# A change to a kernel

A Trainium2 kernel in raw Bass. Each change is traced through the code before it is run; then its result is given, and at the end why.

## The inputs

From the reference program:

~~~python
kernel_name = 'mk_seq_preln_d2_jaxref_r8_997d31'
~~~

The reference program's inputs, by name, type and shape:

~~~text
L0_attn_x: float32 [1, 2048, 256]
L0_attn_Wq: float32 [16, 256, 16]
L0_attn_bq: float32 [16, 16]
L0_attn_Wk: float32 [16, 256, 16]
L0_attn_bk: float32 [16, 16]
L0_attn_Wv: float32 [16, 256, 16]
L0_attn_bv: float32 [16, 16]
L0_attn_Wo: float32 [256, 256]
L0_attn_bo: float32 [256]
L0_ffn_gate_weight: float32 [32, 256]
L0_ffn_gate_up_proj: float32 [32, 192, 256]
L0_ffn_down_proj: float32 [32, 256, 96]
L0_ffn_merge_groups: int32 [32]
L0_ffn_dominant_experts: int32 [8]
L1_attn_Wq: float32 [256, 256]
L1_attn_bq: float32 [256]
L1_attn_Wk: float32 [256, 256]
L1_attn_bk: float32 [256]
L1_attn_Wv: float32 [256, 256]
L1_attn_bv: float32 [256]
L1_attn_Wo: float32 [256, 256]
L1_attn_bo: float32 [256]
L1_ffn_gate_w: float32 [256, 8]
L1_ffn_w1: float32 [8, 256, 128]
L1_ffn_b1: float32 [8, 128]
L1_ffn_w2: float32 [8, 128, 256]
L1_ffn_b2: float32 [8, 256]
L1_ffn_shared_w1: float32 [256, 256]
L1_ffn_shared_b1: float32 [256]
L1_ffn_shared_w2: float32 [256, 256]
L1_ffn_shared_b2: float32 [256]
~~~

## The kernel

This version passes the check below. Parts that the changes do not touch are left out, as marked.

~~~python
from contextlib import ExitStack
import concourse.bass as bass
from concourse import mybir
F32 = mybir.dt.float32
BF16 = mybir.dt.bfloat16
I32 = mybir.dt.int32
U32 = mybir.dt.uint32
ALU = mybir.AluOpType
ACT = mybir.ActivationFunctionType
AX = mybir.AxisListType
P = 128
T = 2048
D = 256
KD = D // P
NT = T // P
TB = 512
NB = T // TB
TPB = TB // P
H = 16
HD = D // H
G = 4
NG = H // G
EPS = 1e-5
NEG = -3.0e38
ONES_PAIR = 1.0019378662109375
R_SLOPE = 0
R_POS = 6
R_QK = 12
R_MAX = R_QK + 6 * HD
KA = R_MAX
KB = R_MAX + 3
Q_PARTS = (0, 0, 0, 1, 1, 2)
K_PARTS = (0, 1, 2, 0, 1, 0)
E0 = 32
G0 = 8
I0 = 96
M0 = G0 * I0 // P
E1 = 8
H1 = 128
M1 = E1 + 2
MMAX = max(M0, M1)
ACC_BANKS = (0, 1)
TR_BANK = 2
SIDE_BANK = 3
HID_BANKS = (4, 5, 6, 7)
O_BANK = 4
A_BANKS = (5, 6, 7)
def pass_a_items():
    blocks = []
    for b in range(NB):
        items = []
        for i in range(TPB * b, TPB * b + TPB):
            keys = (i + 1) * P
            for c in range(keys // TB):
                items += [(i, h, 1, c * TB, TB) for h in range(G)]
            w = keys % TB
            if w:
                n = min(G, TB // w)
                items += [(i, h, n, keys - w, w) for h in range(0, G, n)]
        blocks.append(items)
    return blocks
def pass_b_units():
    return [(b, j, TB - max(0, j - TPB * b) * P) for b in range(NB) for j in range(TPB * (b + 1))]
STACK_DMAS = 18
UNITS = pass_b_units()
NU = len(UNITS)
A_BLOCKS = pass_a_items()
A_STEPS = [s for b in range(NB) for s in [("max", it) for it in A_BLOCKS[b]] + [("row", b)]]
NA = len(A_STEPS)
assert NA % len(A_BANKS) == 0 and NU % 2 == 0
NSTEP = NG * NA
NBLK = NG * NB
ROWS_NS = 6500
OUT_NS = 2000
# ... lines 75 to 77 left out
    def step_ready(n):
        grp, kind = n // NA, A_STEPS[n % NA][0]
        if grp >= 2 and len(pv_end) < (grp - 1) * NU:
            return None
        if kind == "row":
            return step_end[n - 1] + 400
        return step_end[n - 3] + 100 if n >= 3 else 0.0
# ... lines 85 to 91 left out
        blk = k // NU * NB + b
# ... lines 93 to 126 left out
SCHEDULE, _ = schedule()
def side_order():
    order, waiting = [], None
    for event in SCHEDULE:
        if event[0] == "values":
            if waiting is not None:
                order.append(waiting)
                waiting = None
            k = event[1]
            b, j, _ = UNITS[k % NU]
            if j == TPB * (b + 1) - 1:
                waiting = ("output", k // NU * NB + b)
        elif event[0] == "step":
            order.append(event)
            if waiting is not None:
                order.append(waiting)
                waiting = None
    order.append(waiting)
    return order
SIDE_ORDER = side_order()
ACC_ORDER = [("out", p) for p in range(4)]
for _b in range(NB):
    ACC_ORDER += [("out", p) for p in (2 * _b + 4, 2 * _b + 5) if p < NT // 2]
    ACC_ORDER += [("down", 2 * _b), ("down", 2 * _b + 1)]
def two_layers(nc, x, wq0, bq0, wk0, bk0, wv0, bv0, wo0, bo0, router0, gate_up0, down0, merge0, dominant0,
               wq1, bq1, wk1, bk1, wv1, bv1, wo1, bo1, router1, w1, b1, w2, b2, sw1, sb1, sw2, sb2,
               slope_parts, expert_of_row, out):
    with ExitStack() as ctx:
        def sb(name, shape, dt=F32):
            return ctx.enter_context(nc.sbuf_tensor(name, shape, dt))
        def sem(name):
            return ctx.enter_context(nc.semaphore(name))
        def sems(name, n):
            return [sem(f"{name}{i}") for i in range(n)]
        psum = ctx.enter_context(nc.psum_tensor("psum", [P, 8, TB], F32))
        xs = sb("xs", [P, NT, D])
        xT = sb("xT", [P, KD, T])
        yT = xT
# ... lines 165 to 175 left out
        w_attn = sb("w_attn", [P, 4, KD, D])
        w_mix = sb("w_mix", [P, 5120])
        gate_w = w_mix[:, 0:KD * G0 * I0].rearrange("p (k c) -> p k c", k=KD)
        up_w = w_mix[:, 1536:1536 + KD * G0 * I0].rearrange("p (k c) -> p k c", k=KD)
        down_w = w_mix[:, 3072:3072 + M0 * D].rearrange("p (m c) -> p m c", m=M0)
        w1_s = w_mix[:, 0:KD * E1 * H1].rearrange("p (k e c) -> p k e c", k=KD, e=E1)
        sw1_s = w_mix[:, 2048:2048 + KD * D].rearrange("p (k c) -> p k c", k=KD)
        w2_s = w_mix[:, 2560:2560 + M1 * D].rearrange("p (m c) -> p m c", m=M1)
        area = sb("area", [P, 2560])
        xn = area[:, 0:2 * TPB * D].rearrange("p (s q c) -> p s q c", s=2, q=TPB)
        y_n = area[:, 0:2 * TB].rearrange("p (s c) -> p s c", s=2)
        o_t = area[:, 1024:1024 + TB]
        mt = area[0:G * TPB, 1536:1536 + 2 * P].rearrange("p (s c) -> p s c", s=2)
        mr = area[0:G * TPB, 1792:1792 + 2 * P].rearrange("p (s c) -> p s c", s=2)
        mrow = area[0:G * TPB, 2048:2048 + 3 * P].bitcast(BF16).rearrange("p (s r c) -> p s r c", s=2, r=3)
        stats = sb("stats", [P, TPB, 6])
        mv = sb("mv", [P, TPB, 2])
        lnt = sb("lnt", [P, 4, TPB])
        rstd = sb("rstd", [P, TPB])
        ident = sb("ident", [P, P])
# ... lines 196 to 208 left out
        erow = sb("erow", [3 * E1, 1])
        slope_c = sb("slope_c", [3 * H, 1])
        spread0 = sb("spread0", [3 * E0, G0 * I0], BF16)
        spread1 = sb("spread1", [3 * E1, E1 * H1], BF16)
        iota8 = sb("iota8", [P, TPB, E1])
        qk_r = sb("qk_r", [P, 2, TB])
        mx = sb("mx", [P, G, NT, NB])
        nmax = sb("nmax", [P, G, TPB])
        o_r = sb("o_r", [P, TB // 32])
        o_n = sb("o_n", [P, TB])
        rt = sb("rt", [P, 6, TPB, E0])
        rmax = sb("rmax", [P, TPB, 8])
        ridx = sb("ridx", [P, TPB, 8], U32)
# ... lines 222 to 232 left out
        q_parts = nc.dram_tensor("q_parts", [3, NG, NB, G, HD, TB], BF16, kind="Internal").ap()
        k_parts = nc.dram_tensor("k_parts", [3, D, T], BF16, kind="Internal").ap()
        slopes_q = nc.dram_tensor("slopes_q", [2, 3, H, TB], BF16, kind="Internal").ap()
        slopes_k = nc.dram_tensor("slopes_k", [2, 3, H, T], BF16, kind="Internal").ap()
        positions = nc.dram_tensor("positions", [2, T], BF16, kind="Internal").ap()
# ... lines 238 to 250 left out
        ln_tr = sems("ln_tr", 4)
        ln_xT = sems("ln_xT", 4)
# ... lines 253 to 264 left out
        at_exp = sems("at_exp", 2)
        at_pv = sems("at_pv", 2)
        at_ofree = sems("at_ofree", 2)
        at_dve = sems("at_dve", 2)
        at_yn = sems("at_yn", 2)
        at_y = [sems(f"at_y{l}_", 2) for l in range(2)]
        a_mm = sems("a_mm", 2)
        a_max = sems("a_max", 2)
# ... lines 273 to 277 left out
        x_add = sems("x_add", 2)
# ... lines 279 to 290 left out
        SMALL = 19
        MIX_DMAS = 3 * G0 + sum(I0 * g % P + I0 > P for g in range(G0))
        CONST_POOL_1, CONST_POOL = 9, 15
        CONST_DVE_1, CONST_DVE = 3, 7
        A_W = ((wq0, wk0, wv0, wo0), (wq1, wk1, wv1, wo1))
        SIDE = (2 + M0, 3 + E1)
        GATE_ITEMS = (2, 3)
        block = ctx.enter_context(nc.Block())
        @block.sync
        def _(sp):
            xv = x.rearrange("a (i p) c -> p (a i) c", p=P)
            for b in range(NB):
                sp.dma_start(xs[:, b * TPB:(b + 1) * TPB, :], xv[:, b * TPB:(b + 1) * TPB, :]).then_inc(x_in[b], 16)
            def load_attn(l):
                for n, w in enumerate(A_W[l]):
                    sp.dma_start(w_attn[:, n, :, :], w.rearrange("(k p) c -> p k c", p=P)).then_inc(wattn_in[l], 16)
# ... lines 307 to 374 left out
            def store_max(l, blk):
                grp, b = blk // NB, blk % NB
                sp.wait_ge(a_split[l], blk + 1)
                for r in range(3):
                    dst = q_stack[R_MAX + r:R_MAX + r + 1, grp % 2, b, :, :].rearrange("a h c -> a (h c)")
                    sp.dma_start(dst, mrow[:, b % 2, r, :]).then_inc(a_row[l][b % 2], 16)
            def store_y(l, blk):
                grp, b = blk // NB, blk % NB
                r0 = 64 * (grp % 2)
                sp.wait_ge(at_yn[l], blk + 1)
                sp.dma_start(yT[r0:r0 + 64, grp // 2, b * TB:(b + 1) * TB], y_n[0:P:2, b % 2, :]).then_inc(at_y[l][b % 2], 16)
# ... lines 386 to 424 left out
        def _(pool):
# ... lines 426 to 440 left out
            def later_constants(b):
                if b == 0:
                    pool.iota(iota8[:, :, :], pattern=[[0, TPB], [1, E1]], base=0, channel_multiplier=0,
                              allow_small_or_imprecise_dtypes=True).then_inc(const_pool, 1)
                    pool.memset(v_stage[:, :, :, :, :, :], 1.0).then_inc(const_pool, 1)
                elif b == 1:
                    pool.memset(k_stack[96:P, :, :, :].rearrange("p s h t -> p (s h t)").bitcast(F32), ONES_PAIR).then_inc(const_pool, 1)
                elif b == 2:
                    pool.iota(iota_g, pattern=[[1, G0], [0, I0]], base=0, channel_multiplier=0,
                              allow_small_or_imprecise_dtypes=True).then_inc(const_pool, 1)
                    pool.wait_ge(const_pool, CONST_POOL_1 + 4)
                    pool.iota(iota_e, pattern=[[1, E1], [0, H1]], base=0, channel_multiplier=0,
                              allow_small_or_imprecise_dtypes=True).then_inc(const_pool, 1)
                else:
                    pool.memset(o_n[:, :], 0.0).then_inc(const_pool, 1)
            def add_row(n, row, b, after, value):
                pool.wait_ge(after, value)
                xv = xs[:, b * TPB:(b + 1) * TPB, :]
                pool.tensor_tensor(xv, xv, brow[:, row:row + 1, :].broadcast_to([P, TPB, D]), ALU.add).then_inc(xb_done[n], 1)
            def stage_v(l, grp):
                pool.tensor_copy(v_stage[:, grp % 2, :, :, :, 0],
                                 v_all[:, :, grp * G * HD:(grp + 1) * G * HD].rearrange("p i (h d) -> p i h d", d=HD)).then_inc(at_vst[l], 1)
            def split_max(l, n):
# ... lines 464 to 466 left out
                base = 4 * blk
                pool.wait_ge(a_max[l], n + 1)
                if blk >= 2:
                    pool.wait_ge(a_row[l][s], 48 * (blk // 2))
                pool.tensor_tensor(mrow[:, s, 0, :], mt[:, s, :], zeros[0:G * TPB, :], ALU.add).then_inc(a_cut[l], 1)
                pool.wait_ge(a_cut[l], base + 1)
                pool.tensor_tensor(mr[:, s, :], mt[:, s, :], mrow[:, s, 0, :], ALU.subtract).then_inc(a_cut[l], 1)
                pool.wait_ge(a_cut[l], base + 2)
                pool.tensor_tensor(mrow[:, s, 1, :], mr[:, s, :], zeros[0:G * TPB, :], ALU.add).then_inc(a_cut[l], 1)
                pool.wait_ge(a_cut[l], base + 3)
                pool.tensor_tensor(mr[:, s, :], mr[:, s, :], mrow[:, s, 1, :], ALU.subtract).then_inc(a_cut[l], 1)
                pool.wait_ge(a_cut[l], base + 4)
                pool.tensor_tensor(mrow[:, s, 2, :], mr[:, s, :], zeros[0:G * TPB, :], ALU.add).then_inc(a_split[l], 1)
            for l in range(2):
                if l == 0:
                    pool.wait_ge(small_in, 16 * SMALL)
                for b in range(NB):
                    add_row(l, 2 * l + 1, b, ln_xn[2 * l], TPB * (b + 1))
                    for n in range(4 * b, 4 * b + 4):
                        pool.wait_ge(pj_cut[l], n + 1)
                        pool.tensor_tensor(qk_p[:, n % 4, 2, :], qk_r[:, n % 2, :], qk_p[:, n % 4, 1, :], ALU.subtract).then_inc(pj_parts[l], 1)
                    if l == 0:
                        pool.wait_ge(pj_parts[0], 4 * (b + 1))
                        later_constants(b)
                        pool.wait_ge(const_pool, CONST_POOL_1 + (2, 3, 5, 6)[b])
                pool.wait_ge(pj_v[l], NT)
                stage_v(l, 0)
                stage_v(l, 1)
                for what, n in SIDE_ORDER:
                    if what == "output":
                        grp = n // NB + 2
                        if n % NB == NB - 1 and grp < NG:
                            pool.wait_ge(at_pv[l], (grp - 1) * NU)
                            stage_v(l, grp)
                    elif A_STEPS[n % NA][0] == "row":
# ... lines 502 to 506 left out
        def _(act):
            def ln_block(n, b):
                act.wait_ge(ln_var[n], b + 1)
                act.activation(lnt[:, 1, :], lnt[:, 0, :], ACT.Sqrt).then_inc(ln_root[n], 1)
            def ln_evac(n, b):
                for k in range(KD):
                    act.wait_ge(ln_tr[n], KD * b + k + 1)
                    act.activation(xT[:, k, b * TB:(b + 1) * TB], psum[:, TR_BANK, :], ACT.Copy).then_inc(ln_xT[n], 1)
            def project(l, b):
                for n in range(4):
                    which, m = n // 2, n % 2
                    count = 4 * b + n
                    bank = psum[:, HID_BANKS[n], :]
                    bias = (bcol4 if which == 0 else bcol)[:, l, which, m:m + 1]
                    scale = 0.25 if which == 0 else 1.0
                    act.wait_ge(pj_mm[l], count + 1)
                    if count >= 2:
                        act.wait_ge(pj_dve[l], count - 1)
                    if count >= 4:
                        act.wait_ge(pj_out[l][n], 16 * (2, 2, 1, 1)[n] * b)
                    act.activation(qk_p[:, count % 4, 0, :], bank, ACT.Identity, bias=bias, scale=scale).then_inc(pj_act[l], 1)
                    act.activation(qk_f[:, count % 2, :], bank, ACT.Identity, bias=bias, scale=scale).then_inc(pj_act[l], 1)
            for l in range(2):
                ln_block(2 * l, 0)
                ln_block(2 * l, 1)
                ln_evac(2 * l, 0)
                if l == 0:
                    act.wait_ge(const_dve, CONST_DVE_1)
                for b in range(NB):
                    if b + 1 < NB:
                        ln_evac(2 * l, b + 1)
                    if b + 2 < NB:
                        ln_block(2 * l, b + 2)
                    project(l, b)
                for k in range(NG * NU):
                    w = UNITS[k % NU][2]
                    for hh in range(2):
                        act.wait_ge(at_score[l], 2 * k + hh + 1)
                        if hh == 0 and k >= 2:
                            act.wait_ge(at_pv[l], k - 1)
                        act.activation(probs[:, (2 * k + hh) % 4, :, 0:w], psum[:, 2 * hh:2 * hh + 2, 0:w], ACT.Exp).then_inc(at_exp[l], 1)
                def hidden_rows(b):
                    if l == 0:
                        for m in range(M0):
                            n = M0 * b + m
                            act.wait_ge(hid_mm[0], n + 1)
                            if n >= 2:
                                act.wait_ge(hid_up[0], n - 1)
                            act.activation(act_out[:, n % 2, :], psum[:, HID_BANKS[2 * (n % 2)], :], ACT.Silu).then_inc(hid_act[0], 1)
                    else:
                        for m in range(M1):
# ... lines 558 to 567 left out
                def route(b):
                    if l == 0:
                        act.wait_ge(side_free[0], GATE_ITEMS[0] * b + 1)
                        act.activation(rt[:, 1, :, :], rt[:, 0, :, :], ACT.Exp).then_inc(r_exp[l], 1)
                    else:
                        act.wait_ge(r_soft[1], b + 1)
                        act.activation(rsmall[:, 1, :], rsmall[:, 0, :], ACT.Exp).then_inc(r_exp[l], 1)
# ... lines 575 to 578 left out
                    if b + 1 < NB:
                        ln_block(2 * l + 1, b + 1)
                    hidden_rows(b)
                    if b + 1 < NB:
                        ln_evac(2 * l + 1, b + 1)
                        route(b + 1)
        @block.tensor
        def _(pe):
            def transpose_rows(n, b):
                pe.wait_ge(ln_xn[n], TPB * (b + 1))
                for k in range(KD):
                    item = KD * b + k
                    if item:
                        pe.wait_ge(ln_xT[n], item)
                    for q in range(TPB):
                        last = pe.transpose(psum[:, TR_BANK, q * P:(q + 1) * P], xn[:, b % 2, q, k * P:(k + 1) * P], ident[:, :])
                    last.then_inc(ln_tr[n], 1)
            def project(l, b):
                if b == 0:
                    pe.wait_ge(wattn_in[l], 64)
                pe.wait_ge(ln_xT[2 * l], KD * (b + 1))
                for n in range(4):
                    which, m = n // 2, n % 2
                    if b:
                        pe.wait_ge(pj_act[l], 2 * (4 * (b - 1) + n + 1))
                    for k in range(KD):
                        last = pe.matmul(psum[:, HID_BANKS[n], :], w_attn[:, which, k, m * P:(m + 1) * P], xT[:, k, b * TB:(b + 1) * TB],
                                         start=(k == 0), stop=(k == KD - 1))
                    last.then_inc(pj_mm[l], 1)
            def project_values(l):
                for n in range(NT // 2):
                    if n < 4:
                        pe.wait_ge(pj_act[l], 2 * (4 * (NB - 1) + n + 1))
                    else:
                        pe.wait_ge(pj_v[l], 2 * (n - 4) + 2)
                    for q in range(2):
                        i = 2 * n + q
                        for k in range(KD):
                            last = pe.matmul(psum[:, HID_BANKS[n % 4], q * D:(q + 1) * D], xT[:, k, i * P:(i + 1) * P], w_attn[:, 2, k, :],
                                             start=(k == 0), stop=(k == KD - 1))
                    last.then_inc(pj_mm[l], 1)
            def step_mm(l, n):
                grp, (kind, what) = n // NA, A_STEPS[n % NA]
                slot = psum[:, A_BANKS[n % 3], :]
                par = grp % 2
                if n >= 3:
                    pe.wait_ge(a_max[l], n - 2)
                if kind == "row":
                    pe.wait_ge(a_nm[l], grp * NB + what + 1)
                    last = pe.transpose(slot[0:G * TPB, 0:P], nmax[:, :, :].rearrange("p h i -> p (h i)"), ident[:, :])
                    last.then_inc(a_mm[l], 1)
                    return
                if n % NA == 0:
                    pe.wait_ge(at_stack[l], (grp + 1) * STACK_DMAS * 16)
                i, h0, nh, s0, w = what
                for h in range(nh):
# ... lines 635 to 638 left out
                    if diag:
                        last = pe.matmul(dst[:, w - P:w], ident_bf[:, :], tri[:, :], start=False, stop=True)
                last.then_inc(a_mm[l], 1)
            def scores(l, k, hh):
                grp, (b, j, w) = k // NU, UNITS[k % NU]
                if j == 0 and hh == 0:
                    pe.wait_ge(a_row[l][b % 2], 48 * (grp * 2 + b // 2 + 1))
                if k:
                    pe.wait_ge(at_exp[l], 2 * (k - 1) + hh + 1)
                for h in (2 * hh, 2 * hh + 1):
                    diag = j >= TPB * b
                    last = pe.matmul(psum[:, h, 0:w], k_stack[0:KB, grp % 2, h, j * P:(j + 1) * P], q_stack[0:KB, grp % 2, b, h, TB - w:TB],
                                     start=True, stop=not diag)
                    if diag:
                        last = pe.matmul(psum[:, h, 0:P], tri[:, :], ident_bf[:, :], start=False, stop=True)
                last.then_inc(at_score[l], 1)
            def values(l, k):
                grp, (b, j, w) = k // NU, UNITS[k % NU]
                blk = grp * NB + b
                if j == 0:
                    if blk:
                        pe.wait_ge(at_ofree[l], blk)
                    if b == 0:
                        pe.wait_ge(at_vst[l], grp + 1)
                pe.wait_ge(at_exp[l], 2 * k + 2)
                for h in range(G):
                    last = pe.matmul(psum[32 * h:32 * h + 32, O_BANK, TB - w:TB], v_stage[:, grp % 2, j, h, :, :].rearrange("p d a -> p (d a)"),
                                     probs[:, (2 * k + h // 2) % 4, h % 2, 0:w], start=(j == 0), stop=(j == TPB * (b + 1) - 1),
                                     skip_group_check=True)
                last.then_inc(at_pv[l], 1)
            def out_pair(l, pair):
                n = ACC_ORDER.index(("out", pair))
                if n >= 2:
                    pe.wait_ge(x_add[l], n - 1)
                for q in range(2):
                    i = 2 * pair + q
                    for k in range(KD):
                        last = pe.matmul(psum[:, ACC_BANKS[n % 2], q * D:(q + 1) * D], yT[:, k, i * P:(i + 1) * P], w_attn[:, 3, k, :],
                                         start=(k == 0), stop=(k == KD - 1))
                last.then_inc(acc_mm[l], 1)
            def logits(l, b):
                pe.wait_ge(ln_xT[2 * l + 1], KD * (b + 1))
                if b:
                    pe.wait_ge(hid_done[l], (M0 if l == 0 else E1) * b)
                ne, w = (E0, r0_s) if l == 0 else (E1, r1_s)
                for q in range(TPB):
                    i = TPB * b + q
                    for k in range(KD):
                        last = pe.matmul(psum[:, SIDE_BANK, q * ne:(q + 1) * ne], xT[:, k, i * P:(i + 1) * P], w[:, k, :],
                                         start=(k == 0), stop=(k == KD - 1))
                last.then_inc(side_mm[l], 1)
            def gate_rows(l, b):
                ne = 3 * (E0 if l == 0 else E1)
# ... lines 692 to 694 left out
                for q in range(TPB):
                    last = pe.transpose(bank[0:ne, q * P:(q + 1) * P], gparts[:, q, 0:ne], ident_bf[:, :])
                last.then_inc(side_mm[l], 1)
                if l == 1:
                    pe.wait_ge(side_free[l], GATE_ITEMS[l] * b + 2)
                    for q in range(TPB):
                        last = pe.transpose(psum[0:E1, SIDE_BANK, q * P:(q + 1) * P], rt[:, 5, q, 0:E1], ident[:, :])
                    last.then_inc(side_mm[l], 1)
            def spread(l, b, m):
                if m == 0:
                    pe.wait_ge(side_free[l], GATE_ITEMS[l] * (b + 1))
                else:
                    pe.wait_ge(hid_done[l], (M0 if l == 0 else E1) * b + m)
                lhs = spread0[:, m * P:(m + 1) * P] if l == 0 else spread1[:, m * P:(m + 1) * P]
                ne = 3 * (E0 if l == 0 else E1)
                pe.matmul(psum[:, SIDE_BANK, :], lhs, gT[0:ne, :], start=True, stop=True).then_inc(side_mm[l], 1)
            def hidden_mm(l, b, m):
                xb = lambda k: xT[:, k, b * TB:(b + 1) * TB]
                if l == 0:
                    n = M0 * b + m
                    if n >= 2:
                        pe.wait_ge(hid_act[0], n - 1)
                        pe.wait_ge(hid_up[0], n - 1)
                    for s, w in enumerate((gate_w, up_w)):
                        for k in range(KD):
                            last = pe.matmul(psum[:, HID_BANKS[2 * (n % 2) + s], :], w[:, k, m * P:(m + 1) * P], xb(k),
                                             start=(k == 0), stop=(k == KD - 1))
                else:
                    n = M1 * b + m
                    if n >= 4:
                        pe.wait_ge(hid_act[1], n - 3)
                    for k in range(KD):
                        w = w1_s[:, k, m, :] if m < E1 else sw1_s[:, k, (m - E1) * P:(m - E1 + 1) * P]
                        last = pe.matmul(psum[:, HID_BANKS[n % 4], :], w, xb(k), start=(k == 0), stop=(k == KD - 1))
                last.then_inc(hid_mm[l], 1)
            def down_pair(l, b, s):
                pair = 2 * b + s
                pe.wait_ge(x_add[l], ACC_ORDER.index(("down", pair)) - 1)
                mm = M0 if l == 0 else M1
                w = down_w if l == 0 else w2_s
                for q in range(2):
                    c0 = (2 * s + q) * P
                    dst = psum[:, ACC_BANKS[pair % 2], q * D:(q + 1) * D]
                    if l == 1:
                        pe.matmul(dst, gTf[:, c0:c0 + P], b2_s[:, :], start=True, stop=False)
                    for m in range(mm):
                        last = pe.matmul(dst, hidden[:, m, c0:c0 + P], w[:, m, :], start=(m == 0 and l == 0), stop=(m == mm - 1))
                last.then_inc(down_mm[l], 1)
            pe.wait_ge(const_pool, 4)
            for l in range(2):
                transpose_rows(2 * l, 0)
                for b in range(NB):
                    if b + 1 < NB:
                        transpose_rows(2 * l, b + 1)
                    project(l, b)
                project_values(l)
                pe.wait_ge(pj_act[l], 8 * NB)
                pe.wait_ge(pj_v[l], NT)
                if l == 0:
                    pe.wait_ge(const_pool, CONST_POOL)
# ... lines 755 to 757 left out
                    if event[0] == "step":
                        step_mm(l, event[1])
                    elif event[0] == "scores":
                        scores(l, event[1], event[2])
                    else:
                        values(l, event[1])
                for par in range(2):
                    pe.wait_ge(at_y[l][par], 16 * NBLK // 2)
                pe.wait_ge(a_max[l], NSTEP)
                out_pair(l, 0)
                out_pair(l, 1)
                out_pair(l, 2)
                out_pair(l, 3)
                pe.wait_ge(wmix_in[l], 16 * (MIX_DMAS if l == 0 else 5))
                transpose_rows(2 * l + 1, 0)
                logits(l, 0)
                for b in range(NB):
                    mm = M0 if l == 0 else M1
                    me = M0 if l == 0 else E1
                    hidden_mm(l, b, 0)
                    hidden_mm(l, b, 1)
                    gate_rows(l, b)
                    for m in range(mm):
                        if m < me:
                            spread(l, b, m)
                        if m + 2 < mm:
                            hidden_mm(l, b, m + 2)
                    if b + 1 < NB:
                        if b + 2 < NB:
                            out_pair(l, 2 * b + 4)
                            out_pair(l, 2 * b + 5)
                        transpose_rows(2 * l + 1, b + 1)
                        logits(l, b + 1)
                    pe.wait_ge(hid_done[l], me * (b + 1))
                    if l == 1:
                        pe.wait_ge(hid_act[1], M1 * (b + 1))
                    down_pair(l, b, 0)
                    down_pair(l, b, 1)
        @block.vector
        def _(dve):
            V = nc.vector
            def layer_norm(n, b):
                if n == 0:
                    dve.wait_ge(x_in[b], 16)
                else:
                    kind, l = ("out", n // 2) if n % 2 else ("down", n // 2 - 1)
                    dve.wait_ge(x_add[l], ACC_ORDER.index((kind, 2 * b + 1)) + 1)
                for q in range(TPB):
                    V.bn_stats(stats[:, q, :], xs[:, b * TPB + q, :]).then_inc(ln_stat[n], 1)
                base = b * 13
                for q in range(TPB):
                    dve.wait_ge(ln_stat[n], base + q + 1)
                    V.bn_aggr(mv[:, q, :], stats[:, q, :]).then_inc(ln_stat[n], 1)
                dve.wait_ge(ln_stat[n], base + 8)
                V.tensor_scalar(lnt[:, 0, :], mv[:, :, 1], EPS, None, ALU.add).then_inc(ln_var[n], 1)
                dve.wait_ge(ln_root[n], b + 1)
                V.reciprocal(rstd[:, :], lnt[:, 1, :]).then_inc(ln_stat[n], 1)
                dve.wait_ge(ln_stat[n], base + 9)
                V.tensor_tensor(lnt[:, 2, :], rstd[:, :], rstd[:, :], ALU.mult).then_inc(ln_stat[n], 1)
                dve.wait_ge(ln_stat[n], base + 10)
                V.tensor_tensor(lnt[:, 3, :], lnt[:, 2, :], lnt[:, 0, :], ALU.mult).then_inc(ln_stat[n], 1)
                dve.wait_ge(ln_stat[n], base + 11)
                V.tensor_scalar(lnt[:, 2, :], lnt[:, 3, :], -0.5, 1.5, ALU.mult, ALU.add).then_inc(ln_stat[n], 1)
                dve.wait_ge(ln_stat[n], base + 12)
                V.tensor_tensor(lnt[:, 3, :], lnt[:, 2, :], rstd[:, :], ALU.mult).then_inc(ln_stat[n], 1)
                dve.wait_ge(ln_stat[n], base + 13)
                if b >= 2:
                    dve.wait_ge(ln_tr[n], KD * (b - 1))
                for q in range(TPB):
                    V.tensor_scalar(xn[:, b % 2, q, :], xs[:, b * TPB + q, :], mv[:, q, 0:1], lnt[:, 3, q:q + 1],
                                    ALU.subtract, ALU.mult).then_inc(ln_xn[n], 1)
            def project(l, b):
                for n in range(4):
                    count = 4 * b + n
                    s, r = count % 4, count % 2
                    dve.wait_ge(pj_act[l], 2 * count + 2)
                    if count >= 2:
                        dve.wait_ge(pj_parts[l], count - 1)
                    V.tensor_tensor(qk_r[:, r, :], qk_f[:, r, :], qk_p[:, s, 0, :], ALU.subtract).then_inc(pj_dve[l], 1)
                    dve.wait_ge(pj_dve[l], count + 1)
                    V.tensor_copy(qk_p[:, s, 1, :], qk_r[:, r, :]).then_inc(pj_cut[l], 1)
            def project_values(l):
                for i in range(NT):
                    dve.wait_ge(pj_mm[l], 4 * NB + i // 2 + 1)
                    V.tensor_tensor(v_all[:, i, :], psum[:, HID_BANKS[i // 2 % 4], i % 2 * D:(i % 2 + 1) * D], brow[:, 2 * l, :],
                                    ALU.add).then_inc(pj_v[l], 1)
            def step_max(l, n):
                kind, what = A_STEPS[n % NA]
                slot = psum[:, A_BANKS[n % 3], :]
                if kind == "max":
                    i, h0, nh, s0, w = what
                    dve.wait_ge(a_mm[l], n + 1)
                    V.tensor_reduce(mx[:, h0:h0 + nh, i, s0 // TB], slot[:, 0:nh * w].rearrange("p (h c) -> p h c", h=nh),
                                    AX.X, ALU.max).then_inc(a_max[l], 1)
                else:
                    blk = n // NA * NB + what
                    dve.wait_ge(a_max[l], n)
                    V.tensor_reduce(nmax[:, :, :], mx[:, :, what * TPB:(what + 1) * TPB, :], AX.X, ALU.max,
                                    negate=True).then_inc(a_nm[l], 1)
                    dve.wait_ge(a_mm[l], n + 1)
                    if blk >= 2:
                        dve.wait_ge(a_split[l], blk - 1)
                    V.tensor_copy(mt[:, what % 2, :], slot[0:G * TPB, 0:P]).then_inc(a_max[l], 1)
            def output(l, blk):
                grp, b = blk // NB, blk % NB
                dve.wait_ge(at_pv[l], grp * NU + sum(1 for v in UNITS if v[0] <= b))
                V.transpose(o_t, psum[:, O_BANK, :]).then_inc(at_ofree[l], 1)
                dve.wait_ge(at_ofree[l], blk + 1)
                ov = o_t.rearrange("p (k d a) -> p k d a", d=HD, a=2)
                nv = o_n[:, :].rearrange("p (k d a) -> p k d a", d=HD, a=2)
                V.reciprocal(o_r[:, :], ov[:, :, 0, 1]).then_inc(at_dve[l], 1)
                dve.wait_ge(at_dve[l], 2 * blk + 1)
                V.tensor_tensor(nv[:, :, :, 0], ov[:, :, :, 0], o_r[:, :].rearrange("p (k a) -> p k a", a=1).broadcast_to([P, TB // 32, HD]),
                                ALU.mult).then_inc(at_dve[l], 1)
                dve.wait_ge(at_dve[l], 2 * blk + 2)
                if blk >= 2:
                    dve.wait_ge(at_y[l][b % 2], 16 * (blk // 2))
                V.transpose(y_n[:, b % 2, :], o_n[:, :]).then_inc(at_yn[l], 1)
            def add_acc(l, kind, pair):
                n = ACC_ORDER.index((kind, pair))
                if kind == "out":
                    dve.wait_ge(acc_mm[l], pair + 1)
                    dve.wait_ge(xb_done[l], NB)
                else:
                    dve.wait_ge(down_mm[l], pair + 1)
                    if l == 1:
                        dve.wait_ge(xb_done[2], pair // 2 + 1)
                xv = xs[:, 2 * pair:2 * pair + 2, :]
                V.tensor_tensor(xv, psum[:, ACC_BANKS[n % 2], :].rearrange("p (i c) -> p i c", i=2), xv, ALU.add).then_inc(x_add[l], 1)
            def bc(a, w):
                return a.rearrange("p (q a) -> p q a", a=1).broadcast_to([P, TPB, w])
            def step(l, ins):
                count[l] += 1
                ins.then_inc(r_dve[l], 1)
                dve.wait_ge(r_dve[l], count[l])
            count = [0, 0]
            def cut_gates(l, b, src, ne):
                rest = rt[:, 4, :, 0:ne]
                gp = lambda r: gparts[:, :, r * ne:(r + 1) * ne]
                step(l, V.tensor_copy(gp(0), src))
                step(l, V.tensor_tensor(rest, src, gp(0), ALU.subtract))
                step(l, V.tensor_copy(gp(1), rest))
                step(l, V.tensor_tensor(rest, rest, gp(1), ALU.subtract))
                V.tensor_copy(gp(2), rest).then_inc(r_gates[l], 1)
# ... lines 902 to 922 left out
            def route1(b):
                lg = rt[:, 0, :, 0:E1]
                dve.wait_ge(side_mm[1], SIDE[1] * b + 1)
                V.tensor_copy(lg, psum[:, SIDE_BANK, 0:TPB * E1].rearrange("p (q e) -> p q e", q=TPB)).then_inc(side_free[1], 1)
                dve.wait_ge(side_free[1], GATE_ITEMS[1] * b + 1)
                for q in range(TPB):
# ... lines 929 to 951 left out
            def mixture(l, b):
                me = M0 if l == 0 else E1
                ne = 3 * (E0 if l == 0 else E1)
                n0 = SIDE[l] * b + 1
                if b:
                    dve.wait_ge(side_mm[l], SIDE[l] * b)
                dve.wait_ge(side_mm[l], n0 + 1)
                V.tensor_copy(gT[0:ne, :], psum[:, SIDE_BANK, :].bitcast(BF16)[0:ne, 0:TB]).then_inc(side_free[l], 1)
                if l == 1:
                    dve.wait_ge(side_mm[1], n0 + 2)
                    V.tensor_copy(gTf, psum[0:E1, SIDE_BANK, :]).then_inc(side_free[1], 1)
                first = n0 + (1 if l == 0 else 2)
                for m in range(me):
                    q = me * b + m
                    if l == 0:
                        dve.wait_ge(hid_act[0], q + 1)
                        V.tensor_tensor(act_up[:, q % 2, :], psum[:, HID_BANKS[2 * (q % 2) + 1], :], act_out[:, q % 2, :],
                                        ALU.mult).then_inc(hid_up[0], 1)
                        dve.wait_ge(hid_up[0], q + 1)
                    else:
                        dve.wait_ge(hid_act[1], M1 * b + m + 1)
                    src = act_up if l == 0 else act_out
                    if m == 0 and b:
                        dve.wait_ge(down_mm[l], 2 * b)
                    dve.wait_ge(side_mm[l], first + m + 1)
                    V.tensor_tensor(hidden[:, m, :], psum[:, SIDE_BANK, :], src[:, q % 2, :], ALU.mult).then_inc(hid_done[l], 1)
            def first_constants():
                dve.wait_ge(small_in, 16 * SMALL)
                V.tensor_scalar(bcol4[:, :, :, :], bcol[:, :, :, :], 0.25, None, ALU.mult).then_inc(const_dve, 1)
                dve.wait_ge(const_pool, CONST_POOL_1)
                V.tensor_scalar(slope_q, zero_rows, slope_c[:, 0:1], None, ALU.add).then_inc(const_dve, 1)
                V.tensor_scalar(slope_k, zero_rows, slope_c[:, 0:1], None, ALU.subtract).then_inc(const_dve, 1)
            def later_constants():
                V.memset(mx[:, :, :, :], NEG).then_inc(const_dve, 1)
                V.tensor_copy(merge_f[:, :], merge_i[:, :]).then_inc(const_dve, 1)
                dve.wait_ge(const_pool, CONST_POOL)
                dve.wait_ge(const_dve, CONST_DVE_1 + 2)
                V.tensor_scalar(spread1[:, :], iota_e.rearrange("p e c -> p (e c)"), erow[:, 0:1], None, ALU.is_equal).then_inc(const_dve, 1)
                V.tensor_scalar(spread0[:, :], iota_g.rearrange("p e c -> p (e c)"), merge_f[:, 0:1], None, ALU.is_equal).then_inc(const_dve, 1)
                dve.wait_ge(const_dve, CONST_DVE)
            for l in range(2):
                layer_norm(2 * l, 0)
                layer_norm(2 * l, 1)
                if l == 0:
                    first_constants()
                for b in range(NB):
                    if b + 2 < NB:
                        layer_norm(2 * l, b + 2)
                    project(l, b)
                if l == 0:
                    later_constants()
                project_values(l)
                for what, n in SIDE_ORDER:
                    if what == "step":
                        step_max(l, n)
                    else:
                        output(l, n)
                route = (route0, route1)[l]
                add_acc(l, "out", 0)
                add_acc(l, "out", 1)
                layer_norm(2 * l + 1, 0)
                add_acc(l, "out", 2)
                add_acc(l, "out", 3)
                route(0)
                for b in range(NB):
                    if b + 1 < NB:
                        layer_norm(2 * l + 1, b + 1)
                    mixture(l, b)
                    if b + 1 < NB:
                        if b + 2 < NB:
                            add_acc(l, "out", 2 * b + 4)
                            add_acc(l, "out", 2 * b + 5)
                        route(b + 1)
                    add_acc(l, "down", 2 * b)
                    add_acc(l, "down", 2 * b + 1)
def slope_constants():
    import math
    import numpy as np
    start = 2 ** (-2 ** (-(math.log2(H) - 3)))
    s = np.array([start * start ** i for i in range(H)], np.float32)
    parts = []
    for _ in range(3):
        top = (s.view(np.uint32) & np.uint32(0xFFFF0000)).view(np.float32)
        parts.append(top)
        s = s - top
    return np.stack(parts, 0).reshape(3 * H, 1).copy()
def kernel(**inputs):
# ... lines 1039 to 1042 left out
    def a(name):
        return _np.asarray(inputs[name])
    def column(v):
        return v.reshape(-1, P).T
    def heads_in(w):
        return w.transpose(1, 0, 2).reshape(D, D)
# ... lines 1049 to 1071 left out
    for name, v in arrays:
        v = _np.ascontiguousarray(v)
        sent[name] = v
        args.append(nc.dram_tensor(name, v.shape, _mybir.dt.from_np(v.dtype), kind="ExternalInput").ap())
    args.append(nc.dram_tensor("out", (1, T, D), _mybir.dt.float32, kind="ExternalOutput").ap())
# ... lines 1077 to 1080 left out
~~~

## The check

Each version is built for the chip and then run in the instruction-level simulator with its race detector on. The run must end, and the outputs must be finite and agree with the reference within bounds. A version can fail by a data race, a semaphore race, a deadlock, NaN or inf, wrong values, a read of memory that it has not written, or a refusal by the build. The simulator fills memory that was never written with NaN and refuses most reads of bytes that still belong to an earlier tile. The race detector takes semaphore waits and drains, with what follows from them, as order. Queue order serves between TensorE's matmuls and transposes, except in the row-tile case below; on another engine it does not order a compute instruction's write after an earlier compute instruction's read, whatever the distance. It also counts as data races, when nothing orders them, two engines on one PSUM bank and 32-partition quadrant, reads included; two matmuls from different row tiles of one tiling mode into one bank and quadrant; and two Pool instructions in which different Q7 cores both read or both write the same 16 partitions, the cores being counted from each operand's start partition. A wait on an engine's compute instruction covers its earlier compute instructions. Most reads of SBUF or PSUM bytes last written under another tensor's name are refused, padding included.

## Change 1, to the kernel above

~~~diff
--- before.py
+++ after.py
@@ -39,10 +39,10 @@
 H1 = 128
 M1 = E1 + 2
 MMAX = max(M0, M1)
-ACC_BANKS = (0, 1)
-TR_BANK = 2
-SIDE_BANK = 3
-HID_BANKS = (4, 5, 6, 7)
+ACC_BANKS = (5, 6)
+TR_BANK = 7
+SIDE_BANK = 0
+HID_BANKS = (1, 2, 3, 4)
 O_BANK = 4
 A_BANKS = (5, 6, 7)
 def pass_a_items():
@@ -144,10 +144,18 @@
     order.append(waiting)
     return order
 SIDE_ORDER = side_order()
-ACC_ORDER = [("out", p) for p in range(4)]
-for _b in range(NB):
-    ACC_ORDER += [("out", p) for p in (2 * _b + 4, 2 * _b + 5) if p < NT // 2]
-    ACC_ORDER += [("down", 2 * _b), ("down", 2 * _b + 1)]
+ACC_ORDER = [("out", p) for p in range(NT // 2)] + [("down", p) for p in range(NT // 2)]
+EARLY_OUTS = NT // 2 - 2
+TAIL_UNIT = NG * NU - TPB * NB + 2
+assert all(e[0] != "step" for e in SCHEDULE[SCHEDULE.index(("values", TAIL_UNIT)):])
+LN_ORDER = [(0, b) for b in range(NB)] + [(1, 0), (1, 1), (1, 2), (2, 0), (1, 3), (2, 1), (2, 2), (2, 3)] + [(3, b) for b in range(NB)]
+def xn_buffer(n, b):
+    def buffer(m, c):
+        at = LN_ORDER.index((m, c)) - NB * (1 if m else 0)
+        return c % 2 if m == 0 else (2, 0, 1)[(at if m < 3 else c) % 3]
+    mine = buffer(n, b)
+    before = [x for x in LN_ORDER[:LN_ORDER.index((n, b))] if buffer(*x) == mine]
+    return mine, before[-1] if before else None
 def two_layers(nc, x, wq0, bq0, wk0, bk0, wv0, bv0, wo0, bo0, router0, gate_up0, down0, merge0, dominant0,
                wq1, bq1, wk1, bk1, wv1, bv1, wo1, bo1, router1, w1, b1, w2, b2, sw1, sb1, sw2, sb2,
                slope_parts, expert_of_row, out):
@@ -182,7 +190,6 @@
         sw1_s = w_mix[:, 2048:2048 + KD * D].rearrange("p (k c) -> p k c", k=KD)
         w2_s = w_mix[:, 2560:2560 + M1 * D].rearrange("p (m c) -> p m c", m=M1)
         area = sb("area", [P, 2560])
-        xn = area[:, 0:2 * TPB * D].rearrange("p (s q c) -> p s q c", s=2, q=TPB)
         y_n = area[:, 0:2 * TB].rearrange("p (s c) -> p s c", s=2)
         o_t = area[:, 1024:1024 + TB]
         mt = area[0:G * TPB, 1536:1536 + 2 * P].rearrange("p (s c) -> p s c", s=2)
@@ -212,6 +219,9 @@
         spread1 = sb("spread1", [3 * E1, E1 * H1], BF16)
         iota8 = sb("iota8", [P, TPB, E1])
         qk_r = sb("qk_r", [P, 2, TB])
+        xn = [area[:, 0:TPB * D].rearrange("p (q c) -> p q c", q=TPB),
+              area[:, TPB * D:2 * TPB * D].rearrange("p (q c) -> p q c", q=TPB),
+              qk_r.rearrange("p (s q) c -> p (s q c)", q=1).rearrange("p (q c) -> p q c", q=TPB)]
         mx = sb("mx", [P, G, NT, NB])
         nmax = sb("nmax", [P, G, TPB])
         o_r = sb("o_r", [P, TB // 32])
@@ -527,16 +537,20 @@
                     act.activation(qk_p[:, count % 4, 0, :], bank, ACT.Identity, bias=bias, scale=scale).then_inc(pj_act[l], 1)
                     act.activation(qk_f[:, count % 2, :], bank, ACT.Identity, bias=bias, scale=scale).then_inc(pj_act[l], 1)
             for l in range(2):
-                ln_block(2 * l, 0)
-                ln_block(2 * l, 1)
-                ln_evac(2 * l, 0)
                 if l == 0:
+                    ln_block(0, 0)
+                    ln_block(0, 1)
+                    ln_evac(0, 0)
                     act.wait_ge(const_dve, CONST_DVE_1)
                 for b in range(NB):
-                    if b + 1 < NB:
-                        ln_evac(2 * l, b + 1)
-                    if b + 2 < NB:
-                        ln_block(2 * l, b + 2)
+                    if l == 0 and b + 1 < NB:
+                        ln_evac(0, b + 1)
+                    if l == 0 and b + 2 < NB:
+                        ln_block(0, b + 2)
+                    if l == 1 and b == 0:
+                        ln_block(2, NB - 1)
+                    if l == 1 and b == 1:
+                        ln_evac(2, NB - 1)
                     project(l, b)
                 for k in range(NG * NU):
                     w = UNITS[k % NU][2]
@@ -582,16 +596,23 @@
                     if b + 1 < NB:
                         ln_evac(2 * l + 1, b + 1)
                         route(b + 1)
+                    if l == 0 and b:
+                        ln_block(2, b - 1)
+                        ln_evac(2, b - 1)
         @block.tensor
         def _(pe):
             def transpose_rows(n, b):
                 pe.wait_ge(ln_xn[n], TPB * (b + 1))
+                buf, _ = xn_buffer(n, b)
+                at = LN_ORDER.index((n, b))
+                if at:
+                    m, c = LN_ORDER[at - 1]
+                    pe.wait_ge(ln_xT[m], KD * (c + 1))
                 for k in range(KD):
-                    item = KD * b + k
-                    if item:
-                        pe.wait_ge(ln_xT[n], item)
+                    if k:
+                        pe.wait_ge(ln_xT[n], KD * b + k)
                     for q in range(TPB):
-                        last = pe.transpose(psum[:, TR_BANK, q * P:(q + 1) * P], xn[:, b % 2, q, k * P:(k + 1) * P], ident[:, :])
+                        last = pe.transpose(psum[:, TR_BANK, q * P:(q + 1) * P], xn[buf][:, q, k * P:(k + 1) * P], ident[:, :])
                     last.then_inc(ln_tr[n], 1)
             def project(l, b):
                 if b == 0:
@@ -667,13 +688,18 @@
                                      skip_group_check=True)
                 last.then_inc(at_pv[l], 1)
             def out_pair(l, pair):
-                n = ACC_ORDER.index(("out", pair))
-                if n >= 2:
-                    pe.wait_ge(x_add[l], n - 1)
+                if pair % 2 == 0:
+                    b = pair // 2
+                    blk = NBLK - NB + b
+                    pe.wait_ge(at_y[l][b % 2], 16 * (blk // 2 + 1))
+                if pair >= 2:
+                    pe.wait_ge(x_add[l], pair - 1)
+                elif pair == 0:
+                    pe.wait_ge(a_max[l], NSTEP)
                 for q in range(2):
                     i = 2 * pair + q
                     for k in range(KD):
-                        last = pe.matmul(psum[:, ACC_BANKS[n % 2], q * D:(q + 1) * D], yT[:, k, i * P:(i + 1) * P], w_attn[:, 3, k, :],
+                        last = pe.matmul(psum[:, ACC_BANKS[pair % 2], q * D:(q + 1) * D], yT[:, k, i * P:(i + 1) * P], w_attn[:, 3, k, :],
                                          start=(k == 0), stop=(k == KD - 1))
                 last.then_inc(acc_mm[l], 1)
             def logits(l, b):
@@ -742,10 +768,13 @@
                 last.then_inc(down_mm[l], 1)
             pe.wait_ge(const_pool, 4)
             for l in range(2):
-                transpose_rows(2 * l, 0)
+                if l == 0:
+                    transpose_rows(0, 0)
                 for b in range(NB):
-                    if b + 1 < NB:
-                        transpose_rows(2 * l, b + 1)
+                    if l == 0 and b + 1 < NB:
+                        transpose_rows(0, b + 1)
+                    if l == 1 and b == 1:
+                        transpose_rows(2, NB - 1)
                     project(l, b)
                 project_values(l)
                 pe.wait_ge(pj_act[l], 8 * NB)
@@ -761,16 +790,14 @@
                         scores(l, event[1], event[2])
                     else:
                         values(l, event[1])
-                for par in range(2):
-                    pe.wait_ge(at_y[l][par], 16 * NBLK // 2)
-                pe.wait_ge(a_max[l], NSTEP)
-                out_pair(l, 0)
-                out_pair(l, 1)
-                out_pair(l, 2)
-                out_pair(l, 3)
+                        pair = event[1] - TAIL_UNIT
+                        if 0 <= pair < EARLY_OUTS:
+                            out_pair(l, pair)
+                transpose_rows(2 * l + 1, 0)
+                pe.wait_ge(at_exp[l], 2 * NG * NU)
+                logits(l, 0)
+                pe.wait_ge(at_ofree[l], NBLK)
                 pe.wait_ge(wmix_in[l], 16 * (MIX_DMAS if l == 0 else 5))
-                transpose_rows(2 * l + 1, 0)
-                logits(l, 0)
                 for b in range(NB):
                     mm = M0 if l == 0 else M1
                     me = M0 if l == 0 else E1
@@ -783,9 +810,9 @@
                         if m + 2 < mm:
                             hidden_mm(l, b, m + 2)
                     if b + 1 < NB:
-                        if b + 2 < NB:
-                            out_pair(l, 2 * b + 4)
-                            out_pair(l, 2 * b + 5)
+                        if b == 0:
+                            out_pair(l, EARLY_OUTS)
+                            out_pair(l, EARLY_OUTS + 1)
                         transpose_rows(2 * l + 1, b + 1)
                         logits(l, b + 1)
                     pe.wait_ge(hid_done[l], me * (b + 1))
@@ -793,10 +820,12 @@
                         pe.wait_ge(hid_act[1], M1 * (b + 1))
                     down_pair(l, b, 0)
                     down_pair(l, b, 1)
+                    if l == 0 and b:
+                        transpose_rows(2, b - 1)
         @block.vector
         def _(dve):
             V = nc.vector
-            def layer_norm(n, b):
+            def ln_statistics(n, b):
                 if n == 0:
                     dve.wait_ge(x_in[b], 16)
                 else:
@@ -810,6 +839,8 @@
                     V.bn_aggr(mv[:, q, :], stats[:, q, :]).then_inc(ln_stat[n], 1)
                 dve.wait_ge(ln_stat[n], base + 8)
                 V.tensor_scalar(lnt[:, 0, :], mv[:, :, 1], EPS, None, ALU.add).then_inc(ln_var[n], 1)
+            def ln_rows(n, b):
+                base = b * 13
                 dve.wait_ge(ln_root[n], b + 1)
                 V.reciprocal(rstd[:, :], lnt[:, 1, :]).then_inc(ln_stat[n], 1)
                 dve.wait_ge(ln_stat[n], base + 9)
@@ -821,11 +852,18 @@
                 dve.wait_ge(ln_stat[n], base + 12)
                 V.tensor_tensor(lnt[:, 3, :], lnt[:, 2, :], rstd[:, :], ALU.mult).then_inc(ln_stat[n], 1)
                 dve.wait_ge(ln_stat[n], base + 13)
-                if b >= 2:
-                    dve.wait_ge(ln_tr[n], KD * (b - 1))
+                buf, before = xn_buffer(n, b)
+                if before is not None:
+                    dve.wait_ge(ln_tr[before[0]], KD * (before[1] + 1))
+                if n % 2 and b == 1:
+                    for par in range(2):
+                        dve.wait_ge(at_y[n // 2][par], 16 * NBLK // 2)
                 for q in range(TPB):
-                    V.tensor_scalar(xn[:, b % 2, q, :], xs[:, b * TPB + q, :], mv[:, q, 0:1], lnt[:, 3, q:q + 1],
+                    V.tensor_scalar(xn[buf][:, q, :], xs[:, b * TPB + q, :], mv[:, q, 0:1], lnt[:, 3, q:q + 1],
                                     ALU.subtract, ALU.mult).then_inc(ln_xn[n], 1)
+            def layer_norm(n, b):
+                ln_statistics(n, b)
+                ln_rows(n, b)
             def project(l, b):
                 for n in range(4):
                     count = 4 * b + n
@@ -874,7 +912,6 @@
                     dve.wait_ge(at_y[l][b % 2], 16 * (blk // 2))
                 V.transpose(y_n[:, b % 2, :], o_n[:, :]).then_inc(at_yn[l], 1)
             def add_acc(l, kind, pair):
-                n = ACC_ORDER.index((kind, pair))
                 if kind == "out":
                     dve.wait_ge(acc_mm[l], pair + 1)
                     dve.wait_ge(xb_done[l], NB)
@@ -883,7 +920,7 @@
                     if l == 1:
                         dve.wait_ge(xb_done[2], pair // 2 + 1)
                 xv = xs[:, 2 * pair:2 * pair + 2, :]
-                V.tensor_tensor(xv, psum[:, ACC_BANKS[n % 2], :].rearrange("p (i c) -> p i c", i=2), xv, ALU.add).then_inc(x_add[l], 1)
+                V.tensor_tensor(xv, psum[:, ACC_BANKS[pair % 2], :].rearrange("p (i c) -> p i c", i=2), xv, ALU.add).then_inc(x_add[l], 1)
             def bc(a, w):
                 return a.rearrange("p (q a) -> p q a", a=1).broadcast_to([P, TPB, w])
             def step(l, ins):
@@ -990,13 +1027,15 @@
                 V.tensor_scalar(spread0[:, :], iota_g.rearrange("p e c -> p (e c)"), merge_f[:, 0:1], None, ALU.is_equal).then_inc(const_dve, 1)
                 dve.wait_ge(const_dve, CONST_DVE)
             for l in range(2):
-                layer_norm(2 * l, 0)
-                layer_norm(2 * l, 1)
                 if l == 0:
+                    layer_norm(0, 0)
+                    layer_norm(0, 1)
                     first_constants()
+                else:
+                    layer_norm(2, NB - 1)
                 for b in range(NB):
-                    if b + 2 < NB:
-                        layer_norm(2 * l, b + 2)
+                    if l == 0 and b + 2 < NB:
+                        layer_norm(0, b + 2)
                     project(l, b)
                 if l == 0:
                     later_constants()
@@ -1004,24 +1043,26 @@
                 for what, n in SIDE_ORDER:
                     if what == "step":
                         step_max(l, n)
-                    else:
-                        output(l, n)
+                        continue
+                    if n == NBLK - 1:
+                        for pair in range(EARLY_OUTS):
+                            add_acc(l, "out", pair)
+                        ln_statistics(2 * l + 1, 0)
+                    output(l, n)
                 route = (route0, route1)[l]
-                add_acc(l, "out", 0)
-                add_acc(l, "out", 1)
-                layer_norm(2 * l + 1, 0)
-                add_acc(l, "out", 2)
-                add_acc(l, "out", 3)
+                ln_rows(2 * l + 1, 0)
                 route(0)
                 for b in range(NB):
                     if b + 1 < NB:
                         layer_norm(2 * l + 1, b + 1)
                     mixture(l, b)
+                    if b == 0:
+                        add_acc(l, "out", EARLY_OUTS)
+                        add_acc(l, "out", EARLY_OUTS + 1)
                     if b + 1 < NB:
-                        if b + 2 < NB:
-                            add_acc(l, "out", 2 * b + 4)
-                            add_acc(l, "out", 2 * b + 5)
                         route(b + 1)
+                    if l == 0 and b:
+                        layer_norm(2, b - 1)
                     add_acc(l, "down", 2 * b)
                     add_acc(l, "down", 2 * b + 1)
 def slope_constants():
~~~

### Trace

1. Hunks in order.
- ACC_BANKS becomes 5,6; TR_BANK 7; SIDE_BANK 0; HID_BANKS 1,2,3,4. O_BANK 4 and A_BANKS 5,6,7 stay.
- ACC_ORDER is outs 0-7, then downs 0-7. EARLY_OUTS=6, TAIL_UNIT, an assert, LN_ORDER and `xn_buffer` are added.
- `xn` is a list: area[0:1024], area[1024:2048], and `qk_r`.
- ACT: blocks of norm n=2 move into layer 0's mixture, (2,3) into layer 1.
- PE: `transpose_rows`, `out_pair` and the call order change. Early outs sit in the attention tail, and the waits on at_y, a_max, at_exp, at_ofree and wmix_in are moved or new.
- DVE: the norm is split into `ln_statistics` and `ln_rows`; `add_acc` picks its bank by pair%2; the call order changes.

2. Constants. Units per group are 4+8+12+16=40, so NG*NU=160 and TAIL_UNIT=160-16+2=146. The last block's units are 144..159. Does the assert hold? `scores` at j==0 of block 3 waits on `a_row`, which needs that block's row step, so every step must precede unit 144's scores. values(146) comes later. The body of `schedule` is left out, but an order with a later step would not serve the old kernel either.

3. Banks going into attention. `project` and `project_values` use 1-4. Before steps and scores PE waits `pj_act` 8*NB and `pj_v` NT, so ACT and DVE have finished with them. Bank 7 (TR): `project(l,3)` waits `ln_xT[2*l]` >= 8, so the last evacuation is done before step 2 writes bank 7. Banks 5,6 in layer 1: the last readers are add_acc down 6 and 7. `transpose_rows(2,3)` waits `ln_xn[2]` >= 16, which DVE reaches only after `x_add[0]` >= 16. Closed.

4. Early outs. out_pair(0) follows values(146) and waits `a_max` NSTEP, so DVE has finished with 5,6,7. yT block 0: blk=12, at_y[0] >= 16*7=112. Could blk 14's DMA supply part of the count? `output(14)` waits `at_y[0]` >= 16*(14//2)=112 before writing y_n, and its store waits at_yn, so that DMA is issued only after 112. Pair 2: blk 13, at_y[1] >= 112, gated alike by blk 15. Pair 4: blk 14, 128, the total. Pair 6: blk 15, at_y[1] >= 128. Each threshold needs complete DMAs.

5. Can these waits stall the tail? out_pair(2) waits x_add >= 1. DVE runs add_acc 0..5 before output(15), after output(14), which waits at_pv = 120+24=144, already issued. acc_mm for pairs 0-5 comes on PE after values 146..151, and nothing there needs output(15). `xb_done[l]` >= 4 comes from Pool before attention. The chain advances.

6. ACC counts. DVE order is outs 0..5, then 6,7 after mixture(0), then downs in order: exactly ACC_ORDER. out_pair(p) waits x_add >= p-1, the previous user of its bank. down_pair(0) waits index 8-1=7, so out 6 has been added; down_pair(7) waits 14, so down 5 has been added. Norm (1,3) waits 8, and (2,0) waits index(down,1)+1=10, reached at the end of iteration 0. Good.

7. Entering the mixture. transposes (2l+1,0) use bank 7, clear since step 4. `logits(l,0)` writes bank 0, last read by the Exps; `at_exp` >= 320 covers all. Hidden uses 1-4: bank 4 is covered by `at_ofree` >= 16. logits(l,0) now precedes the wmix_in wait. Are r0_s and r1_s among those loads? The loads are left out (load_mix). MIX_DMAS counts only group weights for layer 0, which points elsewhere; for layer 1 the five are not printed.

8. xn buffers by hand: (1,0)->2, (1,1)->0, (1,2)->1, (2,0)->2, (1,3)->0, (2,1)->1, (2,2)->2, (2,3)->0, (3,0..3)->2,0,1,2. Predecessor waits: (2,0) on ln_tr[1]>=2; (1,3) on ln_tr[1]>=4; (2,1) on ln_tr[1]>=6; (2,2) on ln_tr[2]>=2; (3,0) on ln_tr[2]>=6. Each transpose is issued in an earlier stretch of PE, so none is circular.

9. qk_r as buffer 2. Does Pool still read qk_r when ln_rows(2l+1,0) writes? Pool's subtracts precede stage_v, whose `at_vst` PE waits for, and DVE waits at_pv at output(15). In the other direction, project(1,0) writes qk_r after `pj_act` >= 2, which follows pj_mm, issued after transpose_rows(2,2). PE matmuls complete in program order. The rearrange of [P,2,512] yields [P,1024], then [P,4,256]: legal and the same tensor. It is called on the handle, a form the API documents.

10. Area. Buffer 0 lies on y_n, which SP may still be reading. (2l+1,1) writes it after both at_y reach 128, through `if n % 2 and b == 1`. Buffer 1 lies on o_t, mt and mr. o_t's readers were waited through at_dve. Pool's reads of mt precede a_split, then the row DMAs, a_row, scores, at_pv and output(15).

11. Shared norm scratch. `mv` is rewritten by bn_aggr after a wait on bn_stats, which is later on DVE than the previous xn writes, so those reads are covered. ln_stat receives 8+5=13 per block, matching base=b*13, and each n runs b in order. Between ln_statistics(2l+1,0) and ln_rows only output(15) runs, and it touches none of lnt, mv, rstd.

12. Interleaving. Iteration 1: DVE runs (1,2), mixture, route(2), (2,0), downs 2,3. ACT runs block(1,2), hidden_rows, evac(1,2), route(2), block(2,0), evac(2,0). PE runs transposes (1,2), logits(2), downs, transposes (2,0). (2,0) waits ln_xT[1] >= 6, already evacuated; (1,3) then waits ln_xT[2] >= 2, which ACT gives at the end of iteration 1. down_pair(3) waits x_add >= 10, available before layer_norm(2,0). Iteration 3: (2,2) only. Layer 1: DVE (2,3), ACT block(2,3) before project, PE transposes before project(1,1), ACT evac at b==1. No cycle; LN_ORDER matches.

13. xT/yT overwrites. Evac(2,b-1) writes block b-1, last read by layer 0's hidden_mm(b-1), earlier on PE than the transposes ACT waits for. Evac(2l+1,0..2) follows outs 0-5, and block 3 follows outs 6,7 in iteration 0. store_y(15) writes block 3 only, disjoint from block 0.

14. xs. Pool's layer 1 add_row(0) can start during layer 0's mixture, after ln_xn[2] >= 4. Block 0's downs were added before that norm, and layer 1's outs wait xb_done[1] >= 4. Nothing else touches block 0 meanwhile. Layer 1's w_attn reload is guarded by unseen SP lines; PE still gives eight acc_mm increments, earlier than before.

15. Forecast. No printed line gives a fault. The riskiest new access is norm rows going into qk_r, closed by the at_vst and at_pv chain and by pj_act. Next are the early outs reading yT, closed by at_y with DVE's gate at 112. What remains is unseen: the schedule assert, the router weights' load and SP's waits. A pass is expected.

Verdict before the run: it passes the check (chance of passing: 83 in 100).

### Result

The version passed the check.

## Why change 1 passed

A near version failed with a data race:

~~~text
RaceCondition: Single-core race (core 0)
WRITE(area) without proper synchronization with prior op READ(area) that updates at_y0_1 to 128, but this WRITE only waited on at_y0_1 >= 112. The prior op is SDMA packets on HWDGE queue of SP (qSPDynamicHW) engines 0,1,2,3,4,5,6,7,8,9,10,11,12,13,14,15 (#248 on engine 0).
Prior Instruction I-541 :  SP DMACopy wait:S[at_yn0]>=16 out=[dt.float32@xT_set+265728:[[4096, 64], [1, 512]]] in=[dt.float32@area_set+512:[[5120, 64], [1, 512]]] queue=qSPDynamicHW mode=Copy oob_is_err=True cce_op=AluOpType.bypass single_packet=False ant_dge_precooked=False  update:S[at_y0_1]+=16
[cut]
~~~

From that version to this one:

~~~diff
--- before.py
+++ after.py
@@ -856,4 +856,7 @@
                 if before is not None:
                     dve.wait_ge(ln_tr[before[0]], KD * (before[1] + 1))
+                if n % 2 and b == 1:
+                    for par in range(2):
+                        dve.wait_ge(at_y[n // 2][par], 16 * NBLK // 2)
                 for q in range(TPB):
                     V.tensor_scalar(xn[buf][:, q, :], xs[:, b * TPB + q, :], mv[:, q, 0:1], lnt[:, 3, q:q + 1],
~~~

The passing result rests most on norm block (2l+1, 1). `xn_buffer(1, 1)` gives buffer 0, `area[:, 0:TPB * D]`, the bytes of `y_n`, which SP's `store_y` still reads. I-541 is `store_y` of block 15: it waits `at_yn0` >= 16, reads `area_set+512` (slot 1) and raises `at_y0_1` to 128.

On DVE the direct wait is in `output(15)`, 16 * (15 // 2) = 112, the value in the message. `add_acc` of pair 4 brings in `at_y[0]` >= 128, so slot 0 is covered. Slot 1's 128 is awaited by PE in `out_pair(6)`, whose `add_acc` comes only after `mixture(l, 0)`, later than norm (1, 1). The near version lacked exactly the `if n % 2 and b == 1` wait, 16 * 16 // 2 = 128 on both parities, and raced there.

Before change 1, PE waited for both parities before `out_pair(l, 0)`, and DVE's `acc_mm` wait carried that.

The rule comes from the check and the message: here VectorE's write needs a wait covering the earlier SP DMA's read. The Trainium skill's DMA page agrees that only the full increment shows a DMA finished. The message names the access, not the DVE instruction; norm (1, 1) is the likely writer.

On a chip. No chip run of this version is shown, and a pass in the simulator leaves that open.

The trace in hindsight. The forecast was right. Step 10 decided it: it places buffer 0 on `y_n` and closes it with the `if n % 2 and b == 1` wait at 128, the very lines the near version lacked. Step 15 ranks `qk_r` as riskiest instead, though step 10 holds the access that broke. Step 2 leaned on the left-out `schedule`, step 7 on the unseen weight loads, and step 14 on unseen SP lines guarding the `w_attn` reload. The pass settles all three for the simulator: the assert held, no router weight was read unwritten, and no reload raced.

To carry over. When an early start splits one full wait into per-block waits, check each buffer that reuses an SP DMA's source bytes: its compute writer needs waits that cover the last DMA's read of every slot it overwrites, not just the count that let the previous fill begin.
